# A change to a kernel

A Trainium2 kernel in raw Bass. Each change is traced through the code before it is run; then its result is given, and at the end why.

## The inputs

From the reference program:

~~~python
kernel_name = 'mk_decoder_postln_d2_seqx_r8_3e023a'
~~~

The reference program's inputs, by name, type and shape:

~~~text
x: float32 [4, 512, 128]
ctx_1024: float32 [4, 77, 128]
L0_attn_ln_gamma: float32 [128]
L0_attn_ln_beta: float32 [128]
L0_attn_Wq: float32 [128, 1024]
L0_attn_Wk: float32 [128, 1024]
L0_attn_Wv: float32 [128, 1024]
L0_attn_Wo: float32 [1024, 128]
L0_xattn_Wq: float32 [128, 1024]
L0_xattn_bq: float32 [1024]
L0_xattn_Wk: float32 [128, 1024]
L0_xattn_bk: float32 [1024]
L0_xattn_Wv: float32 [128, 1024]
L0_xattn_bv: float32 [1024]
L0_xattn_Wo: float32 [1024, 128]
L0_xattn_bo: float32 [128]
L0_xattn_ln_gamma: float32 [128]
L0_xattn_ln_beta: float32 [128]
L0_ffn_router_w: float32 [8, 128]
L0_ffn_w1: float32 [8, 512, 128]
L0_ffn_b1: float32 [8, 512]
L0_ffn_w2: float32 [8, 128, 512]
L0_ffn_b2: float32 [8, 128]
L1_attn_Wq: float32 [128, 1024]
L1_attn_Wk: float32 [128, 1024]
L1_attn_Wv: float32 [128, 1024]
L1_attn_Wg: float32 [128, 1024]
L1_attn_Wa: float32 [128, 16]
L1_attn_ba: float32 [16]
L1_attn_Wo: float32 [1024, 128]
L1_attn_gn_w: float32 [1024]
L1_attn_gn_b: float32 [1024]
L1_xattn_Wq: float32 [128, 512]
L1_xattn_Wk: float32 [128, 512]
L1_xattn_Wv: float32 [128, 512]
L1_xattn_Wo: float32 [512, 128]
L1_xattn_bo: float32 [128]
L1_ffn_Wr: float32 [128, 8]
L1_ffn_br: float32 [8]
L1_ffn_W1: float32 [8, 128, 256]
L1_ffn_b1: float32 [8, 256]
L1_ffn_W2: float32 [8, 256, 128]
L1_ffn_b2: float32 [8, 128]
~~~

## The kernel

This version passes the check below. Parts that the changes do not touch are left out, as marked.

~~~python
from contextlib import ExitStack
import concourse.bass as bass
from concourse import mybir
P = 128
ALU = mybir.AluOpType
ACT = mybir.ActivationFunctionType
AX = mybir.AxisListType.X
F32 = mybir.dt.float32
BF16 = mybir.dt.bfloat16
U32 = mybir.dt.uint32
F32R = mybir.dt.float32r
NB = 4
S = 512
NT = S // P
D = 128
DH = 64
C = 77
H = 16
NPAIR = H // 2
HX1 = 8
E = 8
FT0 = 4
FT1 = 2
EPS = 1e-5
UNITS = H * NT
PB, PC, PD, PE_, PF = 4, 8, 12, 16, 20
WORKS = 24
WORK = 25376
CAP = 2048
# ... lines 30 to 38 stand in the diff
for _name, _w in (("ln_g", 1), ("ln_b", 1), ("bq", 8), ("bk", 8), ("bv", 8), ("bo0", 1),
                  ("gn_w", 8), ("gn_b", 8), ("bo1", 1)):
    COLS[_name] = (_n, _n + _w)
    _n += _w
# ... lines 43 to 45 left out
CONSTS = {"ident": (0, 128), "upto": (128, 256), "after": (256, 384), "block": (384, 512), "iota": (512, 520),
          "tri": (520, 584), "tile": (584, 584 + TILES0), "slot": (584 + TILES0, 584 + 2 * TILES0),
# ... lines 48 to 50 left out
def decoder(nc, T):
    with ExitStack() as ctx:
        def sb(name, shape, dt=F32):
            return ctx.enter_context(nc.sbuf_tensor(name, shape, dt))
        sems = {}
        def sem(name):
            if name not in sems:
# ... lines 58 to 64 stand in the diff
        OT = sb("OT", [P, NPAIR, S])
        with nc.sbuf_tensor("W0_low", [P, 8192], F32R) as W0_low:
            pass
        W0 = sb("W0", [P, 8192])
        with nc.sbuf_tensor("W1_low", [P, 5120], F32R) as W1_low:
            pass
        W1 = sb("W1", [P, 5120])
        cols = sb("cols", [P, NCOLS])
        rows = sb("rows", [P, NROWS])
        cst = sb("cst", [P, NKEPT])
        mask = sb("mask", [P, S], BF16)
        ident_b = sb("ident_b", [P, P], BF16)
        sel = sb("sel", [P, H], BF16)
        rw = sb("rw", [P, 32])
        bn = sb("bn", [P, NT, 6])
        mv = sb("mv", [P, NT, 2])
        lnv = sb("lnv", [P, 6, NT])
        rt = sb("rt", [P, 12, 4, 8])
        ri = sb("ri", [P, 4, 8], U32)
        work = sb("work", [P, WORK])
        gat = sb("gat", [P, 2 * NT * 2 * D])
        oh = sb("oh", [P, NB * NT * 2 * E])
        rk = sb("rk", [P, NB * NT * 2])
# ... lines 88 to 100 stand in the diff
            return cols[:, COLS[name][0] + i:COLS[name][0] + i + 1]
        def const(name, src=cst, start=0):
            a, b = CONSTS[name]
            return src[:, a - start:b - start]
        ident = const("ident")
        upto = const("upto")
        after = const("after")
        block = const("block")
        iota = const("iota")
        def carve(at, n, count=1):
            return [work[:, at + i * n:at + (i + 1) * n] for i in range(count)], at + n * count
# ... lines 112 to 120 left out
        (kdB,), a = carve(0, NPAIR * NB * 2 * C)
        (vcB,), a = carve(a, NB * H * DH)
        (ptB,), a = carve(a, H * S)
        pB, a = carve(a, PW, 3)
        q_at = a = (max(a, end_a) + 7) // 8 * 8
        (qTB,), a = carve(a, NPAIR * S)
# ... lines 127 to 142 stand in the diff
        kTD, a = carve(a, S, 2)
        qeD, a = carve(a, S, 3)
        elD, a = carve(a, S, 3)
# ... lines 146 to 161 left out
        assert a <= WORK, a
        lsel_b = [lselD[:, i * 256:(i + 1) * 256].bitcast(BF16) for i in range(2)]
        def v3(ap, n):
# ... lines 165 to 171 stand in the diff
        Q, K, V_, GATE = range(4)
        D_SPLITS = [(V_, 0), (Q, 0), (K, 0), (GATE, 0), (V_, 1), (Q, 1), (K, 1), (GATE, 1)]
        wqE, wkE, wvE, woE = (W0[:, i * 512:(i + 1) * 512] for i in range(4))
        ctxT = sb("ctxT", [P, NB * C])
        def out_w(ph):
            return {0: woA, 1: woB, 3: woD, 4: woE}[ph]
        def o_slot(w, p):
            if w // NB == 3:
                s = (8 * (w % NB) + p) % 12
                return OT[:, s, :] if s < 8 else oxD[s - 8]
# ... lines 182 to 190 stand in the diff
            return (w + 1) // NB == 0
        def cross_tail(tail, w0, u):
            for b in range(NB - 1):
                k = u - 4 * b - 6
                if 0 <= k < 5:
                    for s in range(2 * k, 2 * k + 2):
                        tail(w0 + b, s)
# ... lines 198 to 202 left out
        def yn(w):
            return w if w < PC else w - NB
        def out_pieces(w):
            return 4 if w < NB - 1 else 1
        y_ready, yT_ready, yt_ready = sem("y_ready"), sem("yT_ready"), sem("yt_ready")
# ... lines 208 to 221 stand in the diff
            for name, value in ENDS[ph - 1]:
                eng.wait_ge(sem(name), value)
        def per_pair(a, m_, b):
            n = NT * m_["k"]
            return a[:, b * n:(b + 1) * n].rearrange("p (t k) -> p t k", t=NT)
        def one_hot(m_, b):
            n = NT * m_["k"] * E
            return oh[:, b * n:(b + 1) * n].rearrange("p (t k e) -> p t k e", t=NT, k=m_["k"])
        def pair(m_, b, t, k):
            i = (b * NT + t) * m_["k"] + k
            return slice(i, i + 1)
# ... lines 233 to 238 stand in the diff
            if i in owner:
                s, n = owner[i]
                pe.wait_ge(s, n)
            owner[i] = (reader, value)
            return bank[i]
        turn = [0]
        def take_next(pe, key, reader, value):
            i = 6 + turn[0] % 2
            turn[0] += 1
            where[key] = bank[i]
# ... lines 249 to 251 left out
        def _(sp):
            sp.dma_start(x_all[:, 0:4, :], T["x"][0].rearrange("(t p) d -> p t d", p=P)).then_inc(dma_in["x0"], 16)
            for i, n in ((0, "L0_attn_Wq"), (2, "L0_attn_Wv")):
                sp.dma_start(W0[:, i * 1024:(i + 1) * 1024], T[n]).then_inc(dma_in["A"], 16)
            for b in range(1, NB):
                sp.dma_start(x_all[:, 4 * b:4 * b + 4, :], T["x"][b].rearrange("(t p) d -> p t d", p=P))\
                    .then_inc(dma_in["x"], 16)
            sp.dma_start(v3(woA, 8), T["L0_attn_Wo"].rearrange("(n p) d -> p n d", p=P)).then_inc(dma_in["woA"], 16)
            sp.dma_start(rows[:, :], T["rows"].partition_broadcast(P)).then_inc(dma_in["late"], 16)
            sp.dma_start(rw[:, :], T["narrow"]).then_inc(dma_in["late"], 16)
            sp.dma_start(ctxT[:, :], T["ctxT"]).then_inc(dma_in["B"], 16)
            for i, n in enumerate(("L0_xattn_Wq", "L0_xattn_Wk", "L0_xattn_Wv")):
# ... lines 264 to 299 stand in the diff
                    .then_inc(dma_in["out"], 16)
            sp.wait_ge(dma_in["out"], 16 * NB)
        @block_ctx.tensor
        def _(pe):
            mm = nc.tensor.matmul
            def tail(w, s, last=False):
                ph = w // NB
                at = tail_steps(w)
                k, pieces = s - at[0], out_pieces(w)
# ... lines 309 to 318 left out
                if s == at[1]:
                    pe.wait_ge(yT_ready, yn(w) + 1)
                    out = take_next(pe, ("yt", w), sem("sum_done"), yn(w) + 1)
# ... lines 322 to 345 left out
            def a_qk(g, w, ready, done):
# ... lines 347 to 349 left out
                mm(out[:, :], w[:, p * P:(p + 1) * P], xnT[b % 2], start=True, stop=True).then_inc(sem(ready), 1)
# ... lines 351 to 423 left out
            def cross_q(c, b):
                n, np_ = c["n"], c["np"]
                pe.wait_ge(xT_ready, c["w0"] - NB + b + 1)
# ... lines 427 to 471 left out
            def cross(ph):
                c = CROSS[ph]
                n, w0 = c["n"], c["w0"]
# ... lines 475 to 497 left out
            def moe_logits(m_, b):
                n, r = m_["n"], m_["r"]
                pe.wait_ge(xT_ready, m_["w0"] - NB + b + 1)
                out = take_next(pe, (n + "lg", b), sem("M_lg"), m_["b0"] + b + 1)
                for t in range(NT):
                    m = mm(out[:, t * E:(t + 1) * E], xT_all[:, b, t * P:(t + 1) * P], rw[:, r * E:(r + 1) * E],
                           start=True, stop=True)
                m.then_inc(sem("M_lgp"), 1)
            def moe_prefix(m_, b):
                pe.wait_ge(sem("M_oh"), m_["b0"] + b + 1)
                out = take_next(pe, (m_["n"] + "pre", b), sem("M_prer"), m_["b0"] + b + 1)
                n = NT * E
                mm(out[:, 0:n], upto, msum[:, :], start=True, stop=True)
                mm(out[:, n:2 * n], upto, msum[:, :], start=True, stop=False)
# ... lines 512 to 534 stand in the diff
                m_ = MOE[ph]
                moe_logits(m_, 2)
                tail(m_["w0"] - 1, 0)
                moe_prefix(m_, 2)
                for s in range(1, 5):
                    tail(m_["w0"] - 1, s)
# ... lines 541 to 546 stand in the diff
                    if 1 <= j <= n:
                        moe_h(m_, j - 1)
                    if j >= 3:
                        moe_y(m_, j - 3)
            def d_alpha(b):
                pe.wait_ge(xT_ready, PC + b + 1)
                out = take_next(pe, ("d_al", b), sem("d_z"), b + 1)
                for t in range(NT):
                    m = mm(out[:, t * H:(t + 1) * H], xT_all[:, b, t * P:(t + 1) * P], rw[:, 16:32], start=True, stop=True)
                m.then_inc(sem("d_al"), 1)
            def d_sums(b):
# ... lines 558 to 564 left out
                mm(out[:, 64:128], after, spD[3], start=True, stop=True).then_inc(sem("d_lcp"), 1)
# ... lines 566 to 569 left out
            def d_v(b, hf, t):
# ... lines 571 to 573 left out
                r, at = slice(t * P, (t + 1) * P), V_ * 1024 + hf * S
                mm(out[:, :], xh_D[b % 2][:, r], wD_high[:, at:at + S], start=True, stop=False)
                mm(out[:, :], xl_D[b % 2][:, r], wD_high[:, at:at + S], start=False, stop=False)
                mm(out[:, :], xh_D[b % 2][:, r], W1_low[:, at:at + S], start=False, stop=True).then_inc(sem("d_vp"), 1)
# ... lines 578 to 586 left out
            def d_decay_to(g, hh):
# ... lines 588 to 591 left out
                mm(out[:, :], ident_b[:, :], mask[:, :], start=False, stop=True).then_inc(sem("d_la"), 1)
# ... lines 593 to 625 left out
            def d_out(g):
# ... lines 627 to 631 left out
                for c in range(NT):
# ... lines 633 to 635 left out
                    for hh in range(2):
                        at = hh * S + c * P
# ... lines 638 to 641 left out
            def d_mean(k, i):
# ... lines 643 to 645 left out
                mm(out[:, 0:4], block, src, start=True, stop=True).then_inc(sem("d_gp"), 1)
# ... lines 647 to 705 left out
        def _(act):
            A = nc.scalar.activation
            chain = [0]
            def link(ins):
                chain[0] += 1
                ins.then_inc(act_chain, 1)
                act.wait_ge(act_chain, chain[0])
            def tail(w, s):
                ph, b = w // NB, w % NB
                at = tail_steps(w)
                if s == at[0] + out_pieces(w) - 1:
# ... lines 717 to 720 left out
                    if ph in (1, 4):
                        A(yT[:, :], src[:, :], ACT.Identity, bias=col("bo0" if ph == 1 else "bo1")).then_inc(yT_ready, 1)
                    else:
                        A(yT[:, :], src[:, :], ACT.Copy).then_inc(yT_ready, 1)
                if s == at[4]:
                    keep_xT(w)
            def keep_xT(w):
                act.wait_ge(xTp_ready, w + 1)
                A(xT_all[:, w % NB, :], where["xT", w][:, :], ACT.Copy).then_inc(xT_ready, 1)
# ... lines 730 to 736 left out
            def a_v(b, hf, t):
# ... lines 738 to 741 left out
                A(v3(vA[hf], NT)[:, t, :], where["a_v", n][:, :], ACT.Copy).then_inc(sem("a_vs"), 1)
            def a_evac(g, proj, dst, done, scale):
# ... lines 744 to 746 left out
                A(dst[g % 2], where[proj, g][:, :], ACT.Copy, scale=scale).then_inc(sem(done), 1)
# ... lines 748 to 764 left out
            def a_o(g):
# ... lines 766 to 768 left out
                A(OT[:, g % 8, :], bank[5][:, :], ACT.Copy).then_inc(sem("a_o"), 1)
            act.dma_start(cst[:, :], T["consts"][:, 0:NKEPT]).then_inc(dma_in["small"], 16)
            act.dma_start(cols[:, :], T["cols"]).then_inc(dma_in["small"], 16)
            act.dma_start(W0[:, 1024:2048], T["L0_attn_Wk"]).then_inc(dma_in["A"], 16)
            act.dma_start(masks_in, T["consts"][:, NKEPT:NCONSTS]).then_inc(dma_in["masks"], 16)
# ... lines 774 to 826 left out
            def cross_exp(c, b, t):
# ... lines 828 to 832 left out
                A(p, p, ACT.Exp, scale=0.125).then_inc(sem(n + "_e"), 1)
            def cross_o(c, b):
                n, np_ = c["n"], c["np"]
                act.wait_ge(y_ready, yn(c["w0"]) + b)
# ... lines 837 to 845 left out
            def cross_pt(c, b, t):
# ... lines 847 to 849 left out
                if t == 0 and b:
                    act.wait_ge(sem(n + "_pv"), c["np"] * b)
# ... lines 852 to 856 left out
            def cross(ph):
                c = CROSS[ph]
                n, w0 = c["n"], c["w0"]
# ... lines 860 to 881 left out
            def moe_exp(m_, b):
                n = m_["n"]
                act.wait_ge(sem("M_d"), m_["b0"] + b + 1)
                if n == "C":
                    A(lnv[:, 4, :], lnv[:, 3, :], ACT.Exp).then_inc(sem("M_e"), 1)
                else:
                    A(rt[:, 2, :, :], rt[:, 1, :, :], ACT.Exp).then_inc(sem("M_e"), 1)
            def moe(ph):
                m_ = MOE[ph]
                ft = m_["ft"]
                moe_exp(m_, 2)
                for s in range(5):
                    tail(m_["w0"] - 1, s)
                moe_exp(m_, 3)
                enter(act, ph)
                for j in range(m_["tiles"]):
                    J = m_["j0"] + j
                    act.wait_ge(sem("M_hp"), J + 1)
# ... lines 900 to 908 stand in the diff
                link(A(spD[2], spD[1], ACT.Exp, scale=-1.0))
                A(spD[2], spD[2], ACT.Ln, bias=1.0).then_inc(sem("d_ln"), 1)
            def d_kdec(b):
# ... lines 912 to 914 left out
                A(kdecD[b % 2], lcD[b % 2][:, 64:128], ACT.Exp, scale=-1.0).then_inc(sem("d_kdec"), 1)
            def d_v(b, hf, t):
# ... lines 917 to 920 left out
                A(v3(vD[hf], NT)[:, t, :], where["d_v", n][:, :], ACT.Copy).then_inc(sem("d_vs"), 1)
            def d_decays(g):
# ... lines 923 to 927 left out
                A(elD[g % 3], bank[0][:, :], ACT.Exp, scale=-1.0).then_inc(sem("d_el"), 1)
# ... lines 929 to 939 left out
            def d_tanh(g, i):
                src = where["d_p", g, i][:, :]
                if i < 2:
# ... lines 943 to 945 left out
                    A(tqD[i], src, ACT.Tanh, scale=0.5).then_inc(sem("d_tq"), 1)
                else:
# ... lines 948 to 950 left out
                    A(thD[g % 8], src, ACT.Tanh, scale=0.5).then_inc(sem("d_th"), 1)
            def d_o(g):
# ... lines 953 to 958 left out
                A(o_slot(PD + g // 8, g % 8), bank[5][:, :], ACT.Copy).then_inc(sem("d_o"), 1)
# ... lines 960 to 1014 left out
        def _(dve):
            V = nc.vector
            chain = [0]
            def link(ins):
                chain[0] += 1
                ins.then_inc(dve_chain, 1)
                dve.wait_ge(dve_chain, chain[0])
# ... lines 1022 to 1045 left out
            def tail(w, s):
                ph, b = w // NB, w % NB
                at = tail_steps(w)
                x = x_all[:, 4 * b:4 * b + 4, :]
                if s == at[1]:
                    dve.wait_ge(yt_ready, yn(w) + 1)
                    V.tensor_tensor(res[:, :, :], x, v3(where["yt", w][:, :], NT), ALU.add).then_inc(sem("sum_done"), 1)
# ... lines 1053 to 1072 left out
            def split_rows(src, n, dst, read):
                link(V.tensor_copy(dst[0:n, :], src))
                V.tensor_tensor(spl_r[0:n, :], src, dst[0:n, :], ALU.subtract).then_inc(sem(read[0]), 1)
# ... lines 1076 to 1079 left out
            def a_max(u):
# ... lines 1081 to 1083 left out
                V.tensor_reduce(nmax[:, u % 8:u % 8 + 1], bank[u % 3][:, :], AX, ALU.max, negate=True)\
# ... lines 1085 to 1089 left out
                    dve.wait_ge(sem("a_n"), u - 7)
                V.reciprocal(rsum[1][:, r], rsum[0][:, r]).then_inc(sem("a_r"), 1)
            loaded(dve, "x0")
            ln_stats(x_all[:, 0:4, :])
# ... lines 1094 to 1099 stand in the diff
            NU = NB * UNITS
            for u in range(NU + 1):
                b, s, g, j = u // UNITS, u % UNITS, u // 8, u % 8
                if u >= 1:
# ... lines 1104 to 1106 left out
                if u < NU:
                    if b:
                        tail(b - 1, s)
                    if u == 22:
                        loaded(dve, "x", DMA_COUNT["x"])
                    if b + 1 < NB and s == 23:
                        ln_stats(x_all[:, 4 * b + 4:4 * b + 8, :])
                    if b + 1 < NB and s == 24:
                        ln_rstd()
                    if b + 1 < NB and s == 25:
                        dve.wait_ge(sem("a_xnp"), b + 1)
                        ln_apply(x_all[:, 4 * b + 4:4 * b + 8, :], v3(xn, NT), rstd=False).then_inc(sem("a_xn"), 1)
# ... lines 1119 to 1157 left out
            def cross(ph):
                c = CROSS[ph]
                n, w0 = c["n"], c["w0"]
# ... lines 1161 to 1185 left out
            def moe_route1(m_, b):
                n = m_["n"]
                dve.wait_ge(sem("M_lgp"), m_["b0"] + b + 1)
                lg = rt[:, 0, :, :]
                src = v3(where[n + "lg", b][:, 0:4 * E], 4)
                if n == "C":
                    V.tensor_copy(lg, src).then_inc(sem("M_lg"), 1)
                    dve.wait_ge(sem("M_lg"), m_["b0"] + b + 1)
# ... lines 1194 to 1196 left out
                    V.tensor_tensor(lnv[:, 3, :], rt[:, 1, :, 1], rt[:, 1, :, 0], ALU.subtract).then_inc(sem("M_d"), 1)
# ... lines 1198 to 1201 left out
                else:
                    br = rows[:, ROWS["br"][0]:ROWS["br"][1]].unsqueeze(1).to_broadcast([P, 4, 8])
                    V.tensor_tensor(lg, src, br, ALU.add).then_inc(sem("M_lg"), 1)
                    dve.wait_ge(sem("M_lg"), m_["b0"] + b + 1)
                    link(V.tensor_reduce(rt[:, 3, :, 0], lg, AX, ALU.max))
                    V.tensor_tensor(rt[:, 1, :, :], lg, bc(rt[:, 3, :, 0:1]), ALU.subtract).then_inc(sem("M_d"), 1)
            def moe_chosen(m_, b):
# ... lines 1209 to 1214 stand in the diff
                    V.tensor_tensor(v3(msum[:, :], NT), one_hot(m_, b)[:, :, 0, :], one_hot(m_, b)[:, :, 1, :], ALU.add)\
                        .then_inc(sem("M_oh"), 1)
                else:
                    V.tensor_copy(v3(msum[:, :], NT), one_hot(m_, b)[:, :, 0, :]).then_inc(sem("M_oh"), 1)
            def moe_route2(m_, b):
                dve.wait_ge(sem("M_e"), m_["b0"] + b + 1)
                w = per_pair(wk, m_, b)
                if m_["n"] == "C":
                    e = lnv[:, 4, :]
                    link(V.tensor_scalar(rt[:, 4, :, 0], e, 1.0, None, ALU.add))
                    link(V.reciprocal(w[:, :, 0], rt[:, 4, :, 0]))
                    link(V.tensor_tensor(w[:, :, 1], w[:, :, 0], e, ALU.mult))
                else:
                    link(V.tensor_reduce(rt[:, 4, :, 0], rt[:, 2, :, :], AX, ALU.add))
# ... lines 1229 to 1238 left out
            def moe_rank(m_, b):
                K, n = m_["k"], NT * E
                dve.wait_ge(sem("M_pre"), m_["b0"] + b + 1)
                src = where[m_["n"] + "pre", b]
                if b == 0:
                    dve.wait_ge(sem("zeroed"), 2)
                for t in range(NT):
                    at = (NT * b + t) * E
                    link(V.tensor_tensor(run[:, at + E:at + 2 * E], run[:, at:at + E], src[:, n + t * E:n + (t + 1) * E], ALU.add))
                V.tensor_tensor(am[:, :], src[:, 0:n], run[:, b * n:(b + 1) * n], ALU.add).then_inc(sem("M_prer"), 1)
                dve.wait_ge(sem("M_prer"), m_["b0"] + b + 1)
                own = tm[:, 0:n * K].rearrange("p (t k e) -> p t k e", t=NT, k=K)
                link(V.tensor_tensor(own, one_hot(m_, b), v3(am[:, :], NT).unsqueeze(2).to_broadcast([P, NT, K, E]), ALU.mult))
                link(V.tensor_reduce(per_pair(rk, m_, b), own, AX, ALU.add))
                to = tm[:, 0:NT * K].rearrange("p (t k) -> p t k", t=NT)
                link(V.scalar_tensor_tensor(out=to, in0=per_pair(ef, m_, b), scalar=float(CAP), in1=per_pair(rk, m_, b),
# ... lines 1255 to 1261 stand in the diff
                t88 = tm2[:, 0:E * E].rearrange("p (i j) -> p i j", i=E)
                link(V.tensor_tensor(t88, cf.unsqueeze(1).to_broadcast([P, E, E]), v3(const("tri"), E), ALU.mult))
                link(V.tensor_reduce(cum, t88, AX, ALU.add))
                past = v3(cmp1, TILES0)[:, 0:n, 0:E - 1]
                count = v3(cmp2, TILES0)[:, 0:n, 0:E - 1]
                shape = [P, n, E - 1]
                link(V.tensor_tensor(past, cum[:, 0:E - 1].unsqueeze(1).to_broadcast(shape),
                                     const("tile")[:, 0:n].unsqueeze(2).to_broadcast(shape), ALU.is_le))
                link(V.tensor_reduce(ej[:, 0:n], past, AX, ALU.add))
                V.tensor_copy(em[:, 0:n], ej[:, 0:n]).then_inc(sem("M_map"), 1)
                link(V.tensor_tensor(count, past, cf[:, 0:E - 1].unsqueeze(1).to_broadcast(shape), ALU.mult))
# ... lines 1273 to 1288 stand in the diff
                moe_rank(m_, 1)
                moe_route1(m_, 2)
                moe_route2(m_, 2)
                for s in range(3):
                    tail(m_["w0"] - 1, s)
                moe_rank(m_, 2)
                for s in range(3, 5):
                    tail(m_["w0"] - 1, s)
# ... lines 1297 to 1299 left out
                enter(dve, ph)
                moe_map(m_)
                for j in range(n + 3):
                    J = m_["j0"] + j
                    if j < n:
                        dve.wait_ge(sem("M_xtp"), J + 1)
                        if J >= 2:
                            dve.wait_ge(sem("M_hp"), J - 1)
# ... lines 1308 to 1318 stand in the diff
            def close_x(m_, b):
# ... lines 1320 to 1326 stand in the diff
                                                   in1=(res if k else x)[:, t, :], op0=ALU.mult, op1=ALU.add)
                    if k == m_["k"] - 1:
                        i.then_inc(sem("M_cb"), 1)
                        dve.wait_ge(sem("M_cb"), m_["b0"] + b + 1)
# ... lines 1331 to 1334 left out
            def d_split_x(b):
                dve.wait_ge(xT_ready, PC + b + 1)
# ... lines 1337 to 1343 left out
            def d_z(b):
                dve.wait_ge(sem("d_al"), b + 1)
                ba = rows[:, ROWS["ba"][0]:ROWS["ba"][1]].unsqueeze(1).to_broadcast([P, NT, H])
                V.tensor_tensor(v3(spD[0], NT), v3(where["d_al", b][:, 0:64], NT), ba, ALU.add).then_inc(sem("d_z"), 1)
# ... lines 1348 to 1359 left out
            def d_silu(g, i):
# ... lines 1361 to 1369 left out
                V.scalar_tensor_tensor(out=out, in0=th, scalar=1.0, in1=where["d_p", g, i][:, :],
                                       op0=ALU.add, op1=ALU.mult).then_inc(sem("d_silu"), 1)
# ... lines 1372 to 1381 left out
            def d_at(g):
# ... lines 1383 to 1385 left out
                for hh in range(2):
                    dve.wait_ge(sem("d_dm"), 2 * g + hh + 1)
                    r = slice(hh * S, (hh + 1) * S)
                    V.scalar_tensor_tensor(out=atD[g % 3][:, r], in0=bank[2 + hh][:, :], scalar=0.25, in1=dmD[g % 2][:, r],
                                           op0=ALU.mult, op1=ALU.mult).then_inc(sem("d_at"), 1)
# ... lines 1391 to 1407 left out
            def d_stats(g):
                dve.wait_ge(sem("d_pv"), g + 1)
                V.bn_stats(gn6[:, 0:6], bank[5][:, :]).then_inc(sem("d_bs"), 1)
# ... lines 1411 to 1420 left out
            def d_spread(k):
# ... lines 1422 to 1428 left out
                V.tensor_tensor(gnD[2][:, 0:4], gnD[2][:, 0:4], gnD[1][:, r], ALU.add).then_inc(sem("d_gs"), 1)
# ... lines 1430 to 1507 left out
        def _(pool):
            G = nc.gpsimd
            chain = [0]
            def link(ins):
# ... lines 1512 to 1518 stand in the diff
                G.tensor_tensor(pA[u % 5], pA[u % 5], rsum[1][:, u % 8:u % 8 + 1].to_broadcast([P, S]), ALU.mult)\
                    .then_inc(sem("a_n"), 1)
            def tail(w, s):
                b = w % NB
                if w // NB == 1 and s == tail_steps(w)[2]:
                    pool.wait_ge(sem("B_own"), b + 1)
                    g, bb = (rows[:, ROWS[k][0]:ROWS[k][1]].unsqueeze(1).to_broadcast([P, NT, D]) for k in ("xg", "xb"))
                    link(G.tensor_tensor(res[:, :, :], res[:, :, :], g, ALU.mult))
                    link(G.tensor_tensor(res[:, :, :], res[:, :, :], bb, ALU.add))
                    G.tensor_tensor(res[:, :, :], res[:, :, :], x_all[:, 4 * b:4 * b + 4, :], ALU.add)\
                        .then_inc(sem("B_sum2"), 1)
            def cross(ph):
# ... lines 1531 to 1539 left out
                G.memset(kd[DH:P, 0:c["np"], :, 0, :], 0.0).then_inc(sem(n + "_zero"), 1)
                if ph == 1:
                    enter(pool, ph)
                G.memset(vcB[DH:P, :], 0.0).then_inc(sem(n + "_zero"), 1)
# ... lines 1544 to 1548 left out
                for u in range(NB * NT + 3):
                    if 1 <= u < NB * NT + 1:
                        pool.wait_ge(sem(n + "_r"), u)
                        i = (u - 1) % 3
                        p = v3(pB[i][:, 0:hs * C], hs)
                        G.tensor_tensor(p, p, statB[3 + i][:, 0:hs].unsqueeze(2).to_broadcast([P, hs, C]), ALU.mult)\
                            .then_inc(sem(n + "_n"), 1)
                    cross_tail(tail, c["w0"], u)
                    if u == 15:
                        moe_scatter(MOE[ph + 1], 0)
            def moe_scatter(m_, b):
                pool.wait_ge(sem("M_idx"), m_["b0"] + b + 1)
                if m_["b0"] + b == 0:
# ... lines 1562 to 1577 stand in the diff
                for s in range(5):
                    tail(m_["w0"] - 1, s)
# ... lines 1580 to 1598 stand in the diff
                for i in range(2):
                    z = G.memset(stD[i], 0.0)
# ... lines 1601 to 1608 stand in the diff
                    G.tensor_tensor(qeD[g % 3], qTD[g % 2], elD[g % 3], ALU.mult).then_inc(sem("d_qe"), 1)
            cross(1)
            moe(2)
# ... lines 1612 to 1614 left out
def kernel(**inputs):
    import numpy as np
    import concourse.bacc as bacc
    from concourse.bass_utils import run_bass_kernel_spmd
    I = {k: np.asarray(v) for k, v in inputs.items()}
    def by_partition(v, n):
        return v.reshape(n, P).T
    arrays = {"x": I["x"]}
    arrays["ctxT"] = I["ctx_1024"].reshape(NB * C, D).T
    for k in ("L0_attn_Wq", "L0_attn_Wk", "L0_attn_Wv", "L0_attn_Wo", "L0_xattn_Wq", "L0_xattn_Wk", "L0_xattn_Wv",
              "L0_xattn_Wo", "L1_attn_Wq", "L1_attn_Wk", "L1_attn_Wv", "L1_attn_Wg", "L1_attn_Wo", "L1_xattn_Wq",
              "L1_xattn_Wk", "L1_xattn_Wv", "L1_xattn_Wo"):
        arrays[k] = I[k]
    def expert(w1, w2, b1, b2, ft):
# ... lines 1629 to 1638 stand in the diff
    arrays["rows"] = np.concatenate([I["L0_xattn_ln_gamma"], I["L0_xattn_ln_beta"], I["L1_attn_ba"], I["L1_ffn_br"]])
    arrays["narrow"] = np.concatenate([I["L0_ffn_router_w"].T, I["L1_ffn_Wr"], I["L1_attn_Wa"]], axis=1)
    i = np.arange(P)
    c = np.zeros((P, NCONSTS), np.float32)
    c[:, 0:128] = np.eye(P)
# ... lines 1644 to 1646 left out
    c[:, 512:520] = np.arange(E)
    c[:, 520:584] = (np.arange(E)[None, :] <= np.arange(E)[:, None]).reshape(1, E * E)
    c[:, 584:584 + TILES0] = np.arange(TILES0)
    c[:, 584 + TILES0:584 + 2 * TILES0] = P * np.arange(TILES0)[None, :] + i[:, None]
    for h in range(H):
        c[[h, 32 + h, 64 + h], CONSTS["sel"][0] + h] = 1.0
    c[:, CONSTS["mask"][0]:CONSTS["mask"][1]] = np.tile((i[:, None] > i[None, :]) * 1e30, (1, NT))
    arrays["consts"] = c
    nc = bacc.Bacc("TRN2", target_bir_lowering=False, num_devices=1)
    T = {}
    feed = {}
    for k, a in arrays.items():
# ... lines 1659 to 1666 stand in the diff
    return r.results[0]["out_0"]
~~~

## The check

Each version is built for the chip and then run in the instruction-level simulator with its race detector on. The run must end, and the outputs must be finite and agree with the reference within bounds. A version can fail by a data race, a semaphore race, a deadlock, NaN or inf, wrong values, a read of memory that it has not written, or a refusal by the build. The simulator fills memory that was never written with NaN and refuses most reads of bytes that still belong to an earlier tile.

## Change 1, to the kernel above

~~~diff
--- before.py
+++ after.py
@@ -30,9 +30,9 @@
 TILES0 = (2 * NB * S + E * (P - 1)) // P
 TILES1 = (NB * S + E * (P - 1)) // P
 XS_ROWS = (E - 1) * CAP + TILES0 * P
-NW = 7
-WIDE = FT0 * 2 * P + FT0 + P
-WIDE1 = FT1 * 2 * P + FT1 + P
+XW = D + 2
+NX = 6
+NY = 5
 PW = H * C + P - C + 1
 COLS = {}
 _n = 0
@@ -58,7 +58,8 @@
                 sems[name] = ctx.enter_context(nc.semaphore(name))
             return sems[name]
         bank = [ctx.enter_context(nc.psum_tensor(f"bank{i}", [P, S], F32)) for i in range(8)]
-        x_all = sb("x_all", [P, NB * NT, D])
+        x_ext = sb("x_ext", [P, NB * NT, XW])
+        x_all = x_ext[:, :, 0:D]
         xT_all = sb("xT_all", [P, NB, S])
         yT = sb("yT", [P, S])
         res = sb("res", [P, NT, D])
@@ -88,13 +89,12 @@
         ef = sb("ef", [P, NB * NT * 2])
         wk = sb("wk", [P, NB * NT * 2])
         s1 = sb("s1", [P, NB * NT * 2], U32)
-        s2 = sb("s2", [P, NB * NT * 2], U32)
         run = sb("run", [P, (NB * NT + 1) * E])
         msum = sb("msum", [P, NT * E])
         am = sb("am", [P, NT * E])
         tm = sb("tm", [P, NT * 2 * E])
         em = sb("em", [P, TILES0], mybir.dt.int32)
-        xi = sb("xi", [P, TILES0], U32)
+        xr = sb("xr", [P, TILES0], mybir.dt.int32)
         ctu = sb("ctu", [P, E], U32)
         HALF = (slice(0, DH), slice(DH, P))
         def col(name, i=0):
@@ -127,16 +127,18 @@
         statB, a = carve(a, 16, 6)
         assert a <= WORK, a
         masks_in = work[:, end_a + 8:end_a + 8 + NCONSTS - NKEPT]
-        xgM, a = carve(q_at, D, 3)
-        xTM, a = carve(a, P, 2)
+        xgM, a = carve(0, XW, NX)
+        idM, a = carve(a, 1, NY)
+        idM = [i.bitcast(U32) for i in idM]
+        assert a <= NPAIR * NB * 2 * C, a
+        xTM, a = carve(q_at, P, 2)
         hTM, a = carve(a, FT0 * P, 3)
-        yM, a = carve(a, D, 3)
+        yM, a = carve(a, D, NY)
         (cmp1,), a = carve(a, TILES0 * E)
         (cmp2,), a = carve(a, TILES0 * E)
-        (tm2,), a = carve(a, NB * NT * 2 * E)
+        (tm2,), a = carve(a, E * E)
         (ej, bj, row), a = carve(a, TILES0 + 1, 3)
-        (s2f,), a = carve(a, NB * NT * 2)
-        (cf, cum, b8), a = carve(a, E, 3)
+        (cf, cum), a = carve(a, E, 2)
         assert a <= q_at + NPAIR * S, a
         vD, a = carve(0, NT * S, 2)
         qTD, a = carve(a, S, 2)
@@ -165,7 +167,6 @@
             return ap.rearrange("p (n k) -> p n k", n=n)
         wqA, wkA, wvA, woA = (W0[:, i * 1024:(i + 1) * 1024] for i in range(4))
         wqB, wkB, wvB, woB = (W1[:, i * 1024:(i + 1) * 1024] for i in range(4))
-        wM = [W0[:, i * WIDE:(i + 1) * WIDE] for i in range(NW)]
         woD = W1[:, 4096:5120]
         wD_high = W0_low[:, 4096:8192]
         xh_D, xl_D = ([W0_low[:, 2048 + (2 * i + j) * S:2048 + (2 * i + j + 1) * S] for j in range(2)] for i in range(2))
@@ -182,9 +183,9 @@
             return OT[:, p, :]
         CROSS = {1: dict(n="B", w0=PB, np=NPAIR, wq=wqB, wk=wkB, wv=wvB, bias=True),
                  4: dict(n="E", w0=PE_, np=HX1 // 2, wq=wqE, wk=wkE, wv=wvE, bias=False)}
-        MOE = {2: dict(n="C", w0=PC, ft=FT0, k=2, tiles=TILES0, j0=0, b0=0, r=0, func=ACT.Gelu, w="wC", wide=WIDE),
-               5: dict(n="F", w0=PF, ft=FT1, k=1, tiles=TILES1, j0=TILES0, b0=NB, r=1, func=ACT.Relu, w="wF",
-                       wide=WIDE1)}
+        MOE = {2: dict(n="C", w0=PC, ft=FT0, k=2, tiles=TILES0, j0=0, b0=0, r=0, func=ACT.Gelu, w1=0, w2=4096, free="B_s"),
+               5: dict(n="F", w0=PF, ft=FT1, k=1, tiles=TILES1, j0=TILES0, b0=NB, r=1, func=ACT.Relu, w1=4096, w2=2048,
+                       free="E_s")}
         TAIL = {0: (11, 16, 19, 19, 26), 1: (1, 3, 4, 5, 11), 2: (0, 1, 2, 3, 4), 3: (6, 7, 8, 8, 9),
                 4: (1, 3, 4, 5, 8), 5: (0, 1, 2, 2, 3)}
         def spread_norm(w):
@@ -208,14 +209,15 @@
         x_ready, xTp_ready, xT_ready = sem("x_ready"), sem("xTp_ready"), sem("xT_ready")
         dve_chain, act_chain, pool_chain = sem("dve_chain"), sem("act_chain"), sem("pool_chain")
         dma_in = {k: sem("dma_" + k) for k in ("x0", "x", "small", "masks", "late", "woA",
-                                               "A", "B", "D", "E", "zero", "out")}
+                                               "A", "B", "D", "E", "zero", "wC", "wF", "out")}
         consts_ready = sem("consts_ready")
         def loaded(eng, what, n=1):
             eng.wait_ge(dma_in[what], 16 * n)
-        DMA_COUNT = {"x": 3, "small": 2, "late": 2, "A": 3, "B": 5, "D": 5, "E": 4, "zero": 10}
+        ZEROS = -(-(XS_ROWS // P) // 15)
+        DMA_COUNT = {"x": 3, "small": 2, "late": 2, "A": 3, "B": 5, "D": 5, "E": 4, "zero": 2 * ZEROS, "wC": 1, "wF": 1}
         ENDS = {0: [("a_pv", 32), ("a_o", 32)],
                 1: [("B_s", 16)],
-                2: [(f"M_ys{i}", 16 * len(range(i, TILES0, 3))) for i in range(3)],
+                2: [(f"M_ys{i}", 16 * len(range(i, TILES0, NY))) for i in range(NY)],
                 3: [("y_ready", 11), ("d_og", 32)],
                 4: [("E_s", 16)]}
         def enter(eng, ph):
@@ -233,6 +235,12 @@
         def gathered(m_, b, t, k):
             i = ((b % (4 // m_["k"])) * NT + t) * m_["k"] + k
             return gat[:, i * D:(i + 1) * D]
+        def slot(m_, J):
+            n = m_["ft"] * P + m_["ft"] + D
+            at = m_["w1"] + (J % NX) * n
+            return W0[:, at:at + n]
+        def second(m_):
+            return v3(W0[:, m_["w2"]:m_["w2"] + E * m_["ft"] * P], E)
         owner = {}
         where = {}
         def take(pe, i, reader, value):
@@ -264,36 +272,51 @@
                 sp.dma_start(W1[:, i * 1024:(i + 1) * 1024], T[n]).then_inc(dma_in["B"], 16)
             sp.dma_start(v3(woB, 8), T["L0_xattn_Wo"].rearrange("(n p) d -> p n d", p=P)).then_inc(dma_in["B"], 16)
             sp.wait_ge(sem("zeroed"), 1)
-            zeros = T["xs"].rearrange("(p n) d -> p (n d)", p=P)
-            wide = XS_ROWS // P * D
-            for i in range(0, wide, 2048):
-                n = min(2048, wide - i)
-                sp.dma_start(zeros[:, i:i + n], gat[:, 0:n]).then_inc(dma_in["zero"], 16)
-            def moe_put(J):
-                sp.wait_ge(sem("M_y"), J + 1)
-                j = J % TILES0
-                sp.dma_start(T["ys"][j * P:(j + 1) * P, :], yM[J % 3]).then_inc(sem(f"M_ys{J % 3}"), 16)
-            def moe_weights(m_):
-                sp.wait_ge(sem("M_map"), m_["b0"] // NB + 1)
+            for ph in (2, 5):
+                blank = T[f"xs{ph}"].rearrange("(n p) d -> p n d", p=P)
+                for i in range(0, XS_ROWS // P, 15):
+                    n = min(15, XS_ROWS // P - i)
+                    sp.dma_start(blank[:, i:i + n, :], v3(gat[:, 0:n * XW], n)).then_inc(dma_in["zero"], 16)
+            def moe_tiles(m_, ph):
+                sp.wait_ge(sem(m_["free"]), NB * NT)
+                sp.wait_ge(sem("M_xi"), m_["b0"] // NB + 1)
+                sp.wait_ge(sem("M_sc"), 16 * NB * NT * (2 + m_["b0"] // NB))
+                rows_of = T[f"xs{ph}"].rearrange("(n p) d -> p n d", p=P)
                 for j in range(m_["tiles"]):
                     J = m_["j0"] + j
                     e = sp.value_load(em[0:1, j:j + 1], min_val=0, max_val=E - 1)
-                    if j >= NW:
-                        moe_put(J - NW)
-                    sp.dma_start(wM[J % NW][:, 0:m_["wide"]], T[m_["w"]][:, bass.ds(e, 1), :])\
-                        .then_inc(sem(f"M_w{J % NW}"), 16)
-                for j in range(m_["tiles"] - NW, m_["tiles"]):
-                    moe_put(m_["j0"] + j)
+                    r = sp.value_load(xr[0:1, j:j + 1], min_val=0, max_val=XS_ROWS // P - 1)
+                    if J >= NX:
+                        sp.wait_ge(sem("M_y"), J - NX + 1)
+                    sp.dma_start(xgM[J % NX], rows_of[:, bass.ds(r, 1), :]).then_inc(sem(f"M_x{J % NX}"), 16)
+                    sp.dma_start(slot(m_, J), T[f"w{ph}"][:, bass.ds(e, 1), :])\
+                        .then_inc(sem(f"M_x{J % NX}"), 16)
+            def moe_back(m_):
+                for i in range(NY):
+                    sp.wait_ge(sem(f"M_ys{i}"), 16 * len(range(i, m_["j0"] + m_["tiles"], NY)))
+                k = m_["k"]
+                back = T["yt"][0:NB * S * 2, :].rearrange("(b t p k) d -> b p t k d", b=NB, t=NT, p=P, k=2)
+                for b in range(NB):
+                    at = (b % (4 // k)) * NT * k * D
+                    if b >= 4 // k:
+                        sp.wait_ge(sem("M_cb"), m_["b0"] + b - 1)
+                    for i in range(k):
+                        sp.dma_start(gat[:, at:at + NT * k * D].rearrange("p (t k d) -> p t k d", t=NT, k=k)[:, :, i, :],
+                                     back[b][:, :, i, :]).then_inc(sem(f"M_g{b}"), 16)
+            sp.dma_start(second(MOE[2]), T["v2"]).then_inc(dma_in["wC"], 16)
             sp.wait_ge(y_ready, 8)
             for i, n in enumerate(("L1_attn_Wq", "L1_attn_Wk", "L1_attn_Wv", "L1_attn_Wg")):
                 sp.dma_start(W1[:, i * 1024:(i + 1) * 1024], T[n]).then_inc(dma_in["D"], 16)
             sp.dma_start(v3(woD, 8), T["L1_attn_Wo"].rearrange("(n p) d -> p n d", p=P)).then_inc(dma_in["D"], 16)
-            moe_weights(MOE[2])
-            enter(sp, 3)
+            moe_tiles(MOE[2], 2)
+            moe_back(MOE[2])
             for i, n in enumerate(("L1_xattn_Wq", "L1_xattn_Wk", "L1_xattn_Wv")):
                 sp.dma_start(W0[:, i * 512:(i + 1) * 512], T[n]).then_inc(dma_in["E"], 16)
             sp.dma_start(v3(woE, 4), T["L1_xattn_Wo"].rearrange("(n p) d -> p n d", p=P)).then_inc(dma_in["E"], 16)
-            moe_weights(MOE[5])
+            enter(sp, 4)
+            sp.dma_start(second(MOE[5]), T["v5"]).then_inc(dma_in["wF"], 16)
+            moe_tiles(MOE[5], 5)
+            moe_back(MOE[5])
             for b in range(NB):
                 sp.wait_ge(x_ready, PF + b + 1)
                 sp.dma_start(T["out"][b].rearrange("(t p) d -> p t d", p=P), x_all[:, 4 * b:4 * b + 4, :])\
@@ -512,23 +535,24 @@
                 mm(out[:, n:2 * n], after, msum[:, :], start=False, stop=True).then_inc(sem("M_pre"), 1)
             def moe_turn(m_, j):
                 J = m_["j0"] + j
-                pe.wait_ge(sem(f"M_x{J % 3}"), 16 * (J // 3 + 1))
+                pe.wait_ge(sem(f"M_x{J % NX}"), 32 * (J // NX + 1))
                 out = take_next(pe, ("moe_x", J), sem("M_xT"), J + 1)
-                nc.tensor.transpose(out[:, 0:P], xgM[J % 3], ident).then_inc(sem("M_xtp"), 1)
+                nc.tensor.transpose(out[:, 0:P], xgM[J % NX][:, 0:D], ident).then_inc(sem("M_xtp"), 1)
+            chosen = {}
             def moe_h(m_, j):
                 J = m_["j0"] + j
-                pe.wait_ge(sem(f"M_w{J % NW}"), 16 * (J // NW + 1))
+                chosen[J] = pe.value_load(em[0:1, j:j + 1], min_val=0, max_val=E - 1)
                 pe.wait_ge(sem("M_xT"), J + 1)
                 out = take(pe, J % 3, sem("M_h"), J + 1)
                 for f in range(m_["ft"]):
-                    m = mm(out[:, f * P:(f + 1) * P], wM[J % NW][:, f * P:(f + 1) * P], xTM[J % 2], start=True, stop=True)
+                    m = mm(out[:, f * P:(f + 1) * P], slot(m_, J)[:, f * P:(f + 1) * P], xTM[J % 2], start=True, stop=True)
                 m.then_inc(sem("M_hp"), 1)
             def moe_y(m_, j):
                 J, ft = m_["j0"] + j, m_["ft"]
                 pe.wait_ge(sem("M_h"), J + 1)
                 out = take(pe, 3 + J % 2, sem("M_y"), J + 1)
                 for f in range(ft):
-                    m = mm(out[:, 0:D], hTM[J % 3][:, f * P:(f + 1) * P], wM[J % NW][:, (ft + f) * P:(ft + f + 1) * P],
+                    m = mm(out[:, 0:D], hTM[J % 3][:, f * P:(f + 1) * P], second(m_)[:, bass.ds(chosen[J], 1), f * P:(f + 1) * P],
                            start=(f == 0), stop=(f == ft - 1))
                 m.then_inc(sem("M_yp"), 1)
             def moe(ph):
@@ -541,6 +565,8 @@
                 moe_logits(m_, 3)
                 moe_prefix(m_, 3)
                 n = m_["tiles"]
+                loaded(pe, "w" + m_["n"], DMA_COUNT["w" + m_["n"]])
+                pe.wait_ge(sem("M_map"), m_["b0"] // NB + 1)
                 for j in range(n + 3):
                     if j < n:
                         moe_turn(m_, j)
@@ -900,9 +926,9 @@
                     if J >= 3:
                         act.wait_ge(sem("M_yp"), J - 2)
                     for f in range(ft):
-                        at = 2 * ft * P + f
+                        at = ft * P + f
                         i = A(hTM[J % 3][:, f * P:(f + 1) * P], bank[J % 3][:, f * P:(f + 1) * P], m_["func"],
-                              bias=wM[J % NW][:, at:at + 1])
+                              bias=slot(m_, J)[:, at:at + 1])
                     i.then_inc(sem("M_h"), 1)
             def d_softplus(b):
                 act.wait_ge(sem("d_az"), b + 1)
@@ -1094,6 +1120,7 @@
             ln_apply(x_all[:, 0:4, :], v3(xn, NT)).then_inc(sem("a_xn"), 1)
             loaded(dve, "small", DMA_COUNT["small"])
             loaded(dve, "masks")
+            V.tensor_scalar(x_ext[:, :, D + 1], const("slot")[:, 0:NB * NT], 2.0, None, ALU.mult)
             V.tensor_copy(ident_b[:, :], ident)
             V.tensor_copy(sel[:, :], const("sel", masks_in, NKEPT))
             V.tensor_copy(mask[:, :], const("mask", masks_in, NKEPT)).then_inc(consts_ready, 1)
@@ -1209,6 +1236,7 @@
                 K = m_["k"]
                 e = per_pair(ef, m_, b)
                 link(V.tensor_copy(e, ri[:, :, 0:K]))
+                V.tensor_copy(x_ext[:, 4 * b:4 * b + 4, D], e[:, :, 0])
                 io = iota.unsqueeze(1).unsqueeze(1).to_broadcast([P, NT, K, E])
                 link(V.tensor_tensor(one_hot(m_, b), io, e.unsqueeze(3).to_broadcast([P, NT, K, E]), ALU.is_equal))
                 if K == 2:
@@ -1255,7 +1283,7 @@
                                             op0=ALU.mult, op1=ALU.add))
                 V.tensor_scalar(per_pair(s1, m_, b), to, -1.0, None, ALU.add).then_inc(sem("M_idx"), 1)
             def moe_map(m_):
-                K, n = m_["k"], m_["tiles"]
+                n = m_["tiles"]
                 link(V.tensor_scalar(ctu[:, :], run[:, NB * NT * E:], float(P - 1), None, ALU.add))
                 link(V.tensor_scalar(ctu[:, :], ctu[:, :], 7, None, ALU.logical_shift_right))
                 link(V.tensor_copy(cf, ctu[:, :]))
@@ -1273,16 +1301,7 @@
                 link(V.tensor_reduce(bj[:, 0:n], count, AX, ALU.add))
                 link(V.scalar_tensor_tensor(out=row[:, 0:n], in0=ej[:, 0:n], scalar=float(CAP // P), in1=bj[:, 0:n],
                                             op0=ALU.mult, op1=ALU.subtract))
-                V.scalar_tensor_tensor(out=xi[:, 0:n], in0=row[:, 0:n], scalar=float(P), in1=const("slot")[:, 0:n],
-                                       op0=ALU.mult, op1=ALU.add).then_inc(sem("M_xi"), 1)
-                link(V.tensor_tensor(b8, cum, cf, ALU.subtract))
-                every = NB * NT * K
-                own = v3(tm2[:, 0:every * E], every)
-                link(V.tensor_tensor(own, v3(oh[:, 0:every * E], every), b8.unsqueeze(1).to_broadcast([P, every, E]), ALU.mult))
-                link(V.tensor_reduce(s2f[:, 0:every], own, AX, ALU.add))
-                link(V.scalar_tensor_tensor(out=s2f[:, 0:every], in0=s2f[:, 0:every], scalar=float(P), in1=rk[:, 0:every],
-                                            op0=ALU.mult, op1=ALU.add))
-                V.tensor_scalar(s2[:, 0:every], s2f[:, 0:every], -1.0, None, ALU.add).then_inc(sem("M_gi"), 1)
+                V.tensor_tensor(xr[:, 0:n], row[:, 0:n], const("tile")[:, 0:n], ALU.add).then_inc(sem("M_xi"), 1)
             def moe(ph):
                 m_ = MOE[ph]
                 n, ft = m_["tiles"], m_["ft"]
@@ -1308,11 +1327,13 @@
                         V.tensor_copy(xTM[J % 2], where["moe_x", J][:, 0:P]).then_inc(sem("M_xT"), 1)
                     if j >= 3:
                         i = J - 3
-                        at = 2 * ft * P + ft
                         dve.wait_ge(sem("M_yp"), i + 1)
-                        if i >= 3:
-                            dve.wait_ge(sem(f"M_ys{i % 3}"), 16 * (i // 3))
-                        V.tensor_tensor(yM[i % 3], bank[3 + i % 2][:, 0:D], wM[i % NW][:, at:at + D], ALU.add)\
+                        if i >= NY:
+                            dve.wait_ge(sem(f"M_ys{i % NY}"), 16 * (i // NY))
+                        x = xgM[i % NX]
+                        V.scalar_tensor_tensor(out=idM[i % NY], in0=x[:, D:D + 1], scalar=ej[:, j - 3:j - 2], in1=x[:, D + 1:D + 2],
+                                               op0=ALU.not_equal, op1=ALU.add)
+                        V.tensor_tensor(yM[i % NY], bank[3 + i % 2][:, 0:D], slot(m_, i)[:, ft * P + ft:ft * P + ft + D], ALU.add)\
                             .then_inc(sem("M_y"), 1)
                 for b in range(1 if ph == 2 else NB):
                     close_x(m_, b)
@@ -1320,7 +1341,7 @@
                 x = x_all[:, 4 * b:4 * b + 4, :]
                 w = per_pair(wk, m_, b)
                 dve.wait_ge(x_ready, m_["w0"] + b)
-                dve.wait_ge(sem(f"M_g{b}"), 16 * NT * 2 + 16 * NT * (m_["b0"] // NB))
+                dve.wait_ge(sem(f"M_g{b}"), 32 + 16 * (m_["b0"] // NB))
                 for k in range(m_["k"]):
                     for t in range(NT):
                         i = V.scalar_tensor_tensor(out=res[:, t, :], in0=gathered(m_, b, t, k), scalar=w[:, t, k:k + 1],
@@ -1512,7 +1533,10 @@
                 chain[0] += 1
                 ins.then_inc(pool_chain, 1)
                 pool.wait_ge(pool_chain, chain[0])
-            G.memset(gat[:, :], 0.0).then_inc(sem("zeroed"), 1)
+            link(G.memset(gat[:, :], 0.0))
+            loaded(pool, "small", DMA_COUNT["small"])
+            G.tensor_scalar(v3(gat[:, 0:15 * XW], 15)[:, :, D + 1], const("slot")[:, 0:1].to_broadcast([P, 15]),
+                            float(2 * NB * S), None, ALU.add).then_inc(sem("zeroed"), 1)
             G.memset(run[:, 0:E], 0.0).then_inc(sem("zeroed"), 1)
             for u in range(NB * UNITS):
                 pool.wait_ge(sem("a_r"), u + 1)
@@ -1562,16 +1586,9 @@
                     loaded(pool, "zero", DMA_COUNT["zero"])
                 for t in range(NT):
                     for k in range(m_["k"]):
-                        G.indirect_dma_start(T["xs"], bass.IndirectOffsetOnAxis(s1[:, pair(m_, b, t, k)], 0),
-                                             x_all[:, 4 * b + t, :], None).then_inc(sem("M_sc"), 16)
-            def moe_gather(m_, b):
-                if b >= 4 // m_["k"]:
-                    pool.wait_ge(sem("M_cb"), m_["b0"] + b - 1)
-                for t in range(NT):
-                    for k in range(m_["k"]):
-                        G.indirect_dma_start(gathered(m_, b, t, k), None, T["ys"],
-                                             bass.IndirectOffsetOnAxis(s2[:, pair(m_, b, t, k)], 0))\
-                            .then_inc(sem(f"M_g{b}"), 16)
+                        G.indirect_dma_start(T["xs2" if m_["n"] == "C" else "xs5"],
+                                             bass.IndirectOffsetOnAxis(s1[:, pair(m_, b, t, k)], 0),
+                                             x_ext[:, 4 * b + t, :], None).then_inc(sem("M_sc"), 16)
             def moe(ph):
                 m_ = MOE[ph]
                 moe_scatter(m_, 1)
@@ -1580,19 +1597,11 @@
                 moe_scatter(m_, 2)
                 moe_scatter(m_, 3)
                 enter(pool, ph)
-                pool.wait_ge(sem("M_xi"), m_["b0"] // NB + 1)
-                pool.wait_ge(sem("M_sc"), 16 * NB * NT * (2 + m_["b0"] // NB))
                 for j in range(m_["tiles"]):
                     J = m_["j0"] + j
-                    if J >= 3:
-                        pool.wait_ge(sem("M_xtp"), J - 2)
-                    G.indirect_dma_start(xgM[J % 3], None, T["xs"], bass.IndirectOffsetOnAxis(xi[:, j:j + 1], 0))\
-                        .then_inc(sem(f"M_x{J % 3}"), 16)
-                pool.wait_ge(sem("M_gi"), m_["b0"] // NB + 1)
-                for i in range(3):
-                    pool.wait_ge(sem(f"M_ys{i}"), 16 * len(range(i, m_["j0"] + m_["tiles"], 3)))
-                for b in range(2 if ph == 2 else NB):
-                    moe_gather(m_, b)
+                    pool.wait_ge(sem("M_y"), J + 1)
+                    G.indirect_dma_start(T["yt"], bass.IndirectOffsetOnAxis(idM[J % NY], 0), yM[J % NY], None)\
+                        .then_inc(sem(f"M_ys{J % NY}"), 16)
             def phase_d():
                 enter(pool, 3)
                 G.memset(lselD, 0.0)
@@ -1601,8 +1610,6 @@
                 z.then_inc(sem("d_zero"), 1)
                 for g in range(32):
                     pool.wait_ge(sem("d_silu"), 2 * g + 1)
-                    if g in (1, 5):
-                        moe_gather(MOE[2], 2 + g // 5)
                     pool.wait_ge(sem("d_el"), g + 1)
                     if g >= 3:
                         pool.wait_ge(sem("d_pv"), g - 2)
@@ -1629,10 +1636,10 @@
         a = w1.transpose(1, 0, 2)
         b = w2.reshape(E, ft, P, D).transpose(2, 0, 1, 3).reshape(P, E, ft * D)
         c = b1.reshape(E, ft, P).transpose(2, 0, 1)
-        return np.concatenate([a, b, c, np.broadcast_to(b2, (P, E, D))], axis=2)
-    arrays["wC"] = expert(I["L0_ffn_w1"].transpose(0, 2, 1), I["L0_ffn_w2"].transpose(0, 2, 1), I["L0_ffn_b1"],
+        return np.concatenate([a, c, np.broadcast_to(b2, (P, E, D))], axis=2), b
+    arrays["w2"], arrays["v2"] = expert(I["L0_ffn_w1"].transpose(0, 2, 1), I["L0_ffn_w2"].transpose(0, 2, 1), I["L0_ffn_b1"],
                           I["L0_ffn_b2"], FT0)
-    arrays["wF"] = expert(I["L1_ffn_W1"], I["L1_ffn_W2"], I["L1_ffn_b1"], I["L1_ffn_b2"], FT1)
+    arrays["w5"], arrays["v5"] = expert(I["L1_ffn_W1"], I["L1_ffn_W2"], I["L1_ffn_b1"], I["L1_ffn_b2"], FT1)
     arrays["cols"] = np.concatenate([by_partition(I[k], n) for k, n in (
         ("L0_attn_ln_gamma", 1), ("L0_attn_ln_beta", 1), ("L0_xattn_bq", 8), ("L0_xattn_bk", 8), ("L0_xattn_bv", 8),
         ("L0_xattn_bo", 1), ("L1_attn_gn_w", 8), ("L1_attn_gn_b", 8), ("L1_xattn_bo", 1))], axis=1)
@@ -1659,8 +1666,9 @@
         a = np.ascontiguousarray(a)
         feed[f"in_{k}"] = a
         T[k] = nc.dram_tensor(f"in_{k}", a.shape, mybir.dt.from_np(a.dtype), kind="ExternalInput").ap()
-    T["xs"] = nc.dram_tensor("xs", (XS_ROWS, D), F32, kind="Internal").ap()
-    T["ys"] = nc.dram_tensor("ys", (TILES0 * P, D), F32, kind="Internal").ap()
+    for ph in (2, 5):
+        T[f"xs{ph}"] = nc.dram_tensor(f"xs{ph}", (XS_ROWS, XW), F32, kind="Internal").ap()
+    T["yt"] = nc.dram_tensor("yt", (NB * S * 2 + P + 1, D), F32, kind="Internal").ap()
     T["out"] = nc.dram_tensor("out_0", (NB, S, D), F32, kind="ExternalOutput").ap()
     decoder(nc, T)
     r = run_bass_kernel_spmd(nc, [feed], core_ids=[0])
~~~

### Trace

1. The diff in order.
- Constants: `NW`/`WIDE` go; `XW`=130, `NX`=6, `NY`=5.
- `x_all` becomes columns 0:128 of `x_ext`; `s2` goes; `xi` becomes int32 `xr`.
- Carve: `xgM` and `idM` move to `work` offset 0; `yM` gets 5 slots; `tm2` shrinks; `s2f`, `b8` go.
- `wM` goes; `MOE` gains `w1`, `w2`, `free`; `slot()` and `second()` address W0.
- Semaphores: `wC`, `wF`, new `zero` count, `M_ys` modulo 5; `M_w*` and `M_gi` go.
- SP: blanks `xs2`/`xs5`, loads tiles and weights, reads back `yt`.
- PE: `M_x` waits of 32, value_load of `em`, second weights indexed at run time.
- ACT: bias out of `slot`.
- DVE: id and expert columns, `xr`, `idM`, new `M_g` counts.
- Pool: `gat` template, wider scatter, output scatter to `yt`.
- Host: split weights; DRAM `xs2`, `xs5`, `yt`.

2. Space. `x_ext` adds 16*2*4 = 128 bytes per partition and `s2` gave back 32*4 = 128. In `work`, `xgM` is 780 and `idM` 5, so 785 <= 4928. From `q_at`: 256+1536+640+312+312+64+120+16 = 3256 <= 4096. Both asserts close.

3. W0. Phase 2: `slot` is 512+4+128 = 644, six make 3864 < 4096, and `second` is 4096..8192. Phase 5: 386*6 = 2316 from 4096 ends at 6412; `second` is 2048..4096; E weights hold 0..2048. No overlap. Is `second(MOE[2])` loaded over live bytes early? The A weights shown end at 4096, B weights are in W1, and phase D's use of 4096:8192 starts after `enter(.., 3)`. `v5` lands over `xh_D`/`xl_D` after `enter(sp, 4)`, which waits `d_og` 32, and the projections that read them feed those groups. Closed on the printed lines.

4. Does xgM at offset 0 hit `kdB`? SP waits `sem(m_["free"])` at 16, the value that `ENDS` uses for the end of B and of E. The score lines are left out; the name and the old use match. `slot` over `woA` comes after `y_ready` 8. Phase D's `vD` over `idM` follows `ENDS[2]`, all `M_ys`.

5. Blank rows. `XS_ROWS//P` = 7*16+39 = 151; steps of 15 give 11 DMAs, the last with n=1, two tensors 22 = `2 * ZEROS`. The template uses 15*130 = 1950 <= 2048 columns. `link(G.memset(...))` orders the memset before the `tensor_scalar`, and `loaded(pool, "small", ...)` covers `slot`. SP's `zeroed` 1 now comes from the tensor_scalar. Row n*128+p carries expert 0 and id 4096+p. Pool waits the full `zero` count before the first scatter, which covers `xs5` also.

6. Id columns. `x_ext[:, :, D + 1]` = 2*(128*tile+p) = 2*token, exact. It follows the `small` wait. x DMAs for b>=1 may be in flight, but they write columns 0:128, so the bytes are disjoint. Column D is written in `moe_chosen` after the linked copy of `e`; later `M_idx` on the same strict-FIFO engine covers it before Pool scatters. Phase 5 rewrites column D after phase 2's `M_sc` 512 has been passed by SP and carried on through `M_x`.

7. Counts. `M_sc`: phase 2 has 32 DMAs = 512 = 16*16*2; phase 5 adds 256, giving 768 = 16*16*3. `M_x`: J=0 waits 32, J=6 waits 64, J=39 (slot 3) waits 32*7, and slot 3 has been used by 3,9,..,39 = 7 times. Both DMAs of a tile add 16, and the next pair of that slot is issued only after `M_y` J-5, past every reader: the PE reads, the ACT bias and the DVE id and bias reads. No partial fill can meet the wait.

8. `M_ys`: i=5 waits 16, i=38 (slot 3) waits 16*7, uses 3,8,..,33 = 7. The wait stands before both the `idM` and `yM` writes, so neither is overwritten under a DMA. `idM` is written just before the `yM` instruction that raises `M_y`; Pool waits `M_y` J+1. Closed.

9. Deadlock? At J=6 SP waits `M_y` 1. PE makes y of tile 0 at j=3, needing tiles 0..3, all loaded. DVE waits `M_ys` of i-5, and Pool issues that after `M_y` i-4. At J=39 SP needs `M_y` 34, already met. In `moe_back` b=2 waits `M_cb` 1, from `close_x(.., 0)`, whose `M_g0` needs only earlier DMAs; b=3 waits `M_cb` 2 from b=1, whose gather is already sent. E weights follow behind that. No cycle among printed lines.

10. `M_g`: two DMAs per b in phase 2 give 32, one more in phase 5 gives 48 = 32+16. The views `back[b][:, :, i, :]` and the gat slice are both p,t,d. Phase 5 uses k=0 rows only. All `M_ys` are waited before any read of `yt`.

11. Values. `xr` = ej*16 - bj + tile, the old `xi` without P and p; its maximum is 112+38 = 150, the bound. `idM` = 2*token + (first expert != tile's expert), so k=0 and k=1 land on the rows read back. Padding gives 4096+p or 4097+p; maximum 4224, and `yt` has 4225 rows. Inside one DMA the indices are unique, since all padding rows share expert 0. `expert` yields [w1 | b1 | b2] and w2, the order `slot` and `second` use.

12. Could two tiles write the same `yt` row in flight? Trailing tiles (say 36, 37, 38, if unused) all hold padding for ej=7 and each writes rows 4097..4224. Pool waits only `M_y` between them, and the Trainium skill's DMA page says that two DMAs on one queue are not ordered. So the dump rows have unordered writes. Nobody reads rows from 4096 up (`T["yt"][0:NB * S * 2, :]`), so no value depends on the order. Whether the detector resolves indirect destinations row by row and reports writes from one queue is not shown. The passing code's indirect scatters into one tensor are also unordered, so whole-tensor treatment with no same-queue exemption is excluded; a row-by-row one is not. This stays open.

13. Legality. `pe.value_load` waits `M_map`; at most three `chosen` values are live. The rhs is [P,1,128] against a [P,128] output, 128 elements each, in SBUF. Whether the matmul builder accepts the extra unit dimension is not shown. Pool touches no PSUM. The DVE id operation reads fp32 SBUF and writes U32 with a [P,1] fp32 pointer scalar. em and xr rewritten in phase 5 are behind all phase 2 tiles.

14. Weighing. Counts, slots, bounds and values close. The riskiest new access is the indirect write to `yt`: live rows are unique and are read only after all `M_ys`. What remains is the overlap in the unread dump rows, a possible race report, and less so a builder refusal of the indexed operand. The forecast is a pass, with a data race as the main alternative.

Verdict before the run: it passes the check (chance of passing: 66 in 100).

### Result

The version failed with a data race.

~~~text
RaceCondition: Single-core race (core 0)
WRITE(yt) without proper synchronization with prior op WRITE(yt) that updates M_ys1 to 16, but this WRITE only waited on M_ys1 >= 0. Both are SDMA packets (numbered per (queue, engine) ring, over the whole run, in the order their producers registered them): prior is packet #33 on SWDGE queue 0 (qPoolDynamic) engine 15; current is packet #37 on SWDGE queue 0 (qPoolDynamic) engine 14: different SDMA engines of one queue, and nothing but a waited semaphore orders packets across engines. Remedy: wait the earlier DMA's semaphore before issuing the later one, or keep every packet of one destination  [cut]
Prior Instruction I-21380 :  PL DMACopy out=[dt.float32@yt_set:[[128, 4225], [1, 128]]] in=[dt.float32@work_set+22992:[[25376, 128], [1, 128]], dt.uint32@work_set+781:[[25376, 128], [1, 1]], R[Pool_last_index_21378]] queue=qPoolDynamic mode=Copy oob_is_err=True cce_op=AluOpType.bypass single_packet=False ant_dge_precooked=False  update:S[M_ys1]+=16
Current Instruction I-21396 :  PL DMACopy out=[dt.float32@yt_set:[[128, 4225], [1, 128]]] in=[dt.float32@work_set+22864:[[25376, 128], [1, 128]], dt.uint32@work_set+780:[[25376, 128], [1, 1]], R[Pool_last_index_21394]] queue=qPoolDynamic mode=Copy oob_is_err=True cce_op=AluOpType.bypass single_packet=False ant_dge_precooked=False  update:S[M_ys0]+=16
~~~

## Trying a fix

Step 12 found it: unordered writes to the dump rows of `yt`. The prior write is tile 1 (`M_ys1` to 16, index at 781), the current one tile 5 (index at 780, `M_ys0`), on engines 15 and 14. Each tile's padding needs rows of its own.

~~~diff
--- before.py
+++ after.py
@@ -131,4 +131,5 @@
         idM, a = carve(a, 1, NY)
         idM = [i.bitcast(U32) for i in idM]
+        idF, a = carve(a, 1, NY)
         assert a <= NPAIR * NB * 2 * C, a
         xTM, a = carve(q_at, P, 2)
@@ -1332,6 +1333,8 @@
                             dve.wait_ge(sem(f"M_ys{i % NY}"), 16 * (i // NY))
                         x = xgM[i % NX]
-                        V.scalar_tensor_tensor(out=idM[i % NY], in0=x[:, D:D + 1], scalar=ej[:, j - 3:j - 2], in1=x[:, D + 1:D + 2],
-                                               op0=ALU.not_equal, op1=ALU.add)
+                        link(V.scalar_tensor_tensor(out=idF[i % NY], in0=x[:, D:D + 1], scalar=ej[:, j - 3:j - 2],
+                                                    in1=x[:, D + 1:D + 2], op0=ALU.not_equal, op1=ALU.add))
+                        V.scalar_tensor_tensor(out=idM[i % NY], in0=const("slot")[:, j - 3:j - 2], scalar=float(2 * NB * S),
+                                               in1=idF[i % NY], op0=ALU.add, op1=ALU.min)
                         V.tensor_tensor(yM[i % NY], bank[3 + i % 2][:, 0:D], slot(m_, i)[:, ft * P + ft:ft * P + ft + D], ALU.add)\
                             .then_inc(sem("M_y"), 1)
@@ -1537,5 +1540,5 @@
             loaded(pool, "small", DMA_COUNT["small"])
             G.tensor_scalar(v3(gat[:, 0:15 * XW], 15)[:, :, D + 1], const("slot")[:, 0:1].to_broadcast([P, 15]),
-                            float(2 * NB * S), None, ALU.add).then_inc(sem("zeroed"), 1)
+                            float(2 * NB * S + TILES0 * P), None, ALU.add).then_inc(sem("zeroed"), 1)
             G.memset(run[:, 0:E], 0.0).then_inc(sem("zeroed"), 1)
             for u in range(NB * UNITS):
@@ -1669,5 +1672,5 @@
     for ph in (2, 5):
         T[f"xs{ph}"] = nc.dram_tensor(f"xs{ph}", (XS_ROWS, XW), F32, kind="Internal").ap()
-    T["yt"] = nc.dram_tensor("yt", (NB * S * 2 + P + 1, D), F32, kind="Internal").ap()
+    T["yt"] = nc.dram_tensor("yt", (NB * S * 2 + TILES0 * P, D), F32, kind="Internal").ap()
     T["out"] = nc.dram_tensor("out_0", (NB, S, D), F32, kind="ExternalOutput").ap()
     decoder(nc, T)
~~~

Padding carries at least 9088, so the minimum gives 4096 + 128*tile + p, distinct for every tile and below the 9088 rows. Live ids stay at most 4095 and pass through. `link` orders the two id steps, `M_ys` guards reuse, and 790 columns fit 4928. Phase 5 reuses dump rows after `enter(pool, 3)` has waited all phase 2 writes. The main remaining risk is another race that stopped runs hid. Chance of passing: 77 in 100.

The patched version passed the check.

The run confirms that distinct dump rows remove the reported race, and no second fault showed; the patched version was not run on a chip. The patch cures the fault: it orders nothing more between scatters and keeps the scatter to `yt`. It costs one linked DVE step per tile and enlarges `yt` from 4225 to 9088 rows. The hunks were tested only together. That Pool runs `phase_d`, and with it `enter(pool, 3)`, before phase 5's scatters rests on calls in left-out lines.

## Why change 1 failed

The deciding rule is in the message and on the Trainium skill's DMA page: nothing but a waited semaphore orders packets across engines. Before the change `moe_put` wrote `T["ys"][j * P:(j + 1) * P, :]`, so the tiles of a phase had disjoint rows by position and needed no order among themselves. On a chip the lost order would touch only rows that `back` never reads (`T["yt"][0:NB * S * 2, :]`), so only the checker objects.

The trace in hindsight. Step 12 reached the place and then left it open: "a row-by-row one is not. This stays open." Step 14 demoted the overlap in the unread dump rows to a possible report. The check forbids unordered writes to the same bytes, whether or not a read follows.

Its example was also confined to trailing tiles. The part-filled last tile of any expert has padding too, and DVE's `M_ys` wait reaches only five tiles back, so two such tiles within four of each other can meet without a wait. Step 11 had both values, "4096+p or 4097+p", without drawing from them that one row can come from two neighbouring partitions, which two different SDMA engines may serve. The same-queue exemption that step 12 weighed did not apply here: both packets are on SWDGE queue 0, and the pair was reported.

The matmul operand doubted in step 13 is in the patched version too and was accepted there. The recounted tile, slot and semaphore numbers hold.

To carry over. When a gather is turned into an indirect scatter by stored ids, compute the ids of the padding rows too, and check that any two scatters without a completion wait between them name disjoint rows, even rows that nothing reads.
